# Router top-2 selection on the Vector engine split into four parts spread over more slots of the attention pipeline

A Trainium2 kernel in raw Bass, reviewed for correctness before it was run.

## The reference

~~~python
import numpy as np
import jax
import jax.numpy as jnp
def _softmax(x, axis=-1):
    return jax.nn.softmax(x, axis=axis)
def _gelu(x):
    return jax.nn.gelu(x, approximate=True)
def _silu(x):
    return jax.nn.silu(x)
def _sigmoid(x):
    return jax.nn.sigmoid(x)
def _layernorm(x, axis=-1, eps=1e-05):
    m = jnp.mean(x, axis=axis, keepdims=True)
    v = jnp.var(x, axis=axis, keepdims=True)
    return (x - m) / jnp.sqrt(v + eps)
def _scatter_add(tgt, idx, src, axis=0):
    return tgt.at[idx].add(src)
def _segment_sum(src, seg, n):
    return jax.ops.segment_sum(src, seg, n)
kernel_name = 'mk_xattn_ffn_d1_seqx_r4_842b16'
def setup_inputs(seed: int=0):
    np.random.seed(seed)
    _w = jnp.asarray
    def _rec_inputs():
        import jax
        import jax.numpy as jnp
        _rk = jax.random.key(seed)
        x = -0.0002928 + 1 * jax.random.normal(jax.random.fold_in(_rk, 1), (8, 512, 256), jnp.float32)
        _lenS = 512 - jax.random.randint(jax.random.fold_in(_rk, 7), (8,), 0, max(1, 512 // 4) + 1, jnp.int32)
        _lenS2 = 512 - jax.random.randint(jax.random.fold_in(_rk, 8), (8,), 0, max(1, 512 // 4) + 1, jnp.int32)
        _ctx_1024P = jax.random.normal(jax.random.fold_in(_rk, 11), (8, 16, 256), jnp.float32)
        _ctx_1024c = jax.random.dirichlet(jax.random.fold_in(_rk, 511), 0.3 * jnp.ones((16,), jnp.float32), (8, 512))
        _ctx_1024t = jnp.einsum('bsk,bkd->bsd', _ctx_1024c, _ctx_1024P)
        _ctx_1024t = _ctx_1024t * jax.lax.rsqrt(jnp.mean(jnp.square(_ctx_1024t)) + 1e-12) * 0.953939
        ctx_1024 = -1.39393e-06 + 0.999914 * (_ctx_1024t + 0.3 * jax.random.normal(jax.random.fold_in(_rk, 611), (8, 512, 256), jnp.float32))
        return (x, ctx_1024)
    x, ctx_1024 = _rec_inputs()
    def _L0_xattn_setup():
        import jax, jax.numpy as jnp
        import numpy as np
        D_MODEL = 256
        NUM_HEADS = 16
        D_HEAD = D_MODEL // NUM_HEADS
        def _split_heads(x):
            B, L, _ = x.shape
            return x.reshape(B, L, NUM_HEADS, D_HEAD).transpose(0, 2, 1, 3)
        key = jax.random.key(seed)
        ks = jax.random.split(key, 10)
        B, L = (2, 512)
        s = 1.0 / np.sqrt(D_MODEL)
        inp = {'x_q': jax.random.normal(ks[0], (B, L, D_MODEL), jnp.float32), 'x_kv': jax.random.normal(ks[1], (B, L, D_MODEL), jnp.float32), 'wq': jax.random.normal(ks[2], (D_MODEL, D_MODEL), jnp.float32) * s, 'bq': jnp.zeros((D_MODEL,), jnp.float32), 'wk': jax.random.normal(ks[3], (D_MODEL, D_MODEL), jnp.float32) * s, 'bk': jnp.zeros((D_MODEL,), jnp.float32), 'wv': jax.random.normal(ks[4], (D_MODEL, D_MODEL), jnp.float32) * s, 'bv': jnp.zeros((D_MODEL,), jnp.float32), 'wo': jax.random.normal(ks[5], (D_MODEL, D_MODEL), jnp.float32) * s, 'bo': jnp.zeros((D_MODEL,), jnp.float32)}
        return inp
    _L0_xattn_all = _L0_xattn_setup()
    _L0_xattn_in = {k: v for k, v in _L0_xattn_all.items() if k in ('wq', 'bq', 'wk', 'bk', 'wv', 'bv', 'wo', 'bo')}
    del _L0_xattn_all
    def _L0_ffn_setup():
        import jax, jax.numpy as jnp
        import numpy as np
        B, S, D, H, E, K = (4, 512, 256, 512, 8, 2)
        TEMP = 5.0
        EPS = 1e-09
        key = jax.random.key(seed)
        k_x, k_wg, k_w1, k_w2 = jax.random.split(key, 4)
        scale = 0.02
        return {'x': jax.random.normal(k_x, (B, S, D), dtype=jnp.float32), 'Wg': jax.random.normal(k_wg, (D, E), dtype=jnp.float32) * scale, 'bg': jnp.zeros((E,), dtype=jnp.float32), 'W1': jax.random.normal(k_w1, (E, D, H), dtype=jnp.float32) * scale, 'b1': jnp.zeros((E, H), dtype=jnp.float32), 'W2': jax.random.normal(k_w2, (E, H, D), dtype=jnp.float32) * scale, 'b2': jnp.zeros((E, D), dtype=jnp.float32)}
    _L0_ffn_all = _L0_ffn_setup()
    _L0_ffn_in = {k: v for k, v in _L0_ffn_all.items() if k in ('Wg', 'bg', 'W1', 'b1', 'W2', 'b2')}
    del _L0_ffn_all
    return {'x': x, 'ctx_1024': ctx_1024, 'L0_xattn_wq': _L0_xattn_in['wq'], 'L0_xattn_bq': _L0_xattn_in['bq'], 'L0_xattn_wk': _L0_xattn_in['wk'], 'L0_xattn_bk': _L0_xattn_in['bk'], 'L0_xattn_wv': _L0_xattn_in['wv'], 'L0_xattn_bv': _L0_xattn_in['bv'], 'L0_xattn_wo': _L0_xattn_in['wo'], 'L0_xattn_bo': _L0_xattn_in['bo'], 'L0_ffn_Wg': _L0_ffn_in['Wg'], 'L0_ffn_bg': _L0_ffn_in['bg'], 'L0_ffn_W1': _L0_ffn_in['W1'], 'L0_ffn_b1': _L0_ffn_in['b1'], 'L0_ffn_W2': _L0_ffn_in['W2'], 'L0_ffn_b2': _L0_ffn_in['b2']}
def reference(x, ctx_1024, L0_xattn_wq, L0_xattn_bq, L0_xattn_wk, L0_xattn_bk, L0_xattn_wv, L0_xattn_bv, L0_xattn_wo, L0_xattn_bo, L0_ffn_Wg, L0_ffn_bg, L0_ffn_W1, L0_ffn_b1, L0_ffn_W2, L0_ffn_b2):
    import jax
    import jax.numpy as jnp
    def _L0_xattn_ref(x_q, x_kv, wq, bq, wk, bk, wv, bv, wo, bo):
        import jax, jax.numpy as jnp
        import numpy as np
        D_MODEL = 256
        NUM_HEADS = 16
        D_HEAD = D_MODEL // NUM_HEADS
        def _split_heads(x):
            B, L, _ = x.shape
            return x.reshape(B, L, NUM_HEADS, D_HEAD).transpose(0, 2, 1, 3)
        q = _split_heads(x_q @ wq.T + bq)
        k = _split_heads(x_kv @ wk.T + bk)
        v = _split_heads(x_kv @ wv.T + bv)
        scale = 1.0 / jnp.sqrt(jnp.asarray(D_HEAD, q.dtype))
        scores = jnp.einsum('bhqd,bhkd->bhqk', q, k) * scale
        attn = jax.nn.softmax(scores, axis=-1)
        out = jnp.einsum('bhqk,bhkd->bhqd', attn, v)
        B, H, Lq, Dh = out.shape
        out = out.transpose(0, 2, 1, 3).reshape(B, Lq, H * Dh)
        return out @ wo.T + bo
    def _L0_ffn_ref(x, Wg, bg, W1, b1, W2, b2):
        import jax, jax.numpy as jnp
        import numpy as np
        B, S, D, H, E, K = (4, 512, 256, 512, 8, 2)
        TEMP = 5.0
        EPS = 1e-09
        logits = jnp.einsum('bsd,de->bse', x, Wg) + bg
        probs = jax.nn.softmax(logits / TEMP, axis=-1)
        vals, idx = jax.lax.top_k(probs, K)
        onehot = jax.nn.one_hot(idx, E, dtype=x.dtype)
        mask = jnp.einsum('bske,bsk->bse', onehot, vals)
        gates = mask / (jnp.sum(mask, axis=-1, keepdims=True) + EPS)
        h = jax.nn.gelu(jnp.einsum('bsd,edh->besh', x, W1) + b1[None, :, None, :], approximate=False)
        out = jnp.einsum('besh,ehd->besd', h, W2) + b2[None, :, None, :]
        y = jnp.einsum('bse,besd->bsd', gates, out)
        return y
    x = x + _L0_xattn_ref(_layernorm(x, axis=-1), ctx_1024, L0_xattn_wq, L0_xattn_bq, L0_xattn_wk, L0_xattn_bk, L0_xattn_wv, L0_xattn_bv, L0_xattn_wo, L0_xattn_bo)
    x = x + _L0_ffn_ref(_layernorm(x, axis=-1), L0_ffn_Wg, L0_ffn_bg, L0_ffn_W1, L0_ffn_b1, L0_ffn_W2, L0_ffn_b2)
    return x
_drawn_inputs = setup_inputs
def setup_inputs(seed=0):
    import zlib
    import numpy as np
    out = dict(_drawn_inputs(seed))
    spreads = {'L0_xattn_bq': (0.0, 0.353),
     'L0_xattn_bk': (0.0, 0.8),
     'L0_xattn_bv': (0.0, 0.1),
     'L0_xattn_bo': (0.0, 0.1),
     'L0_ffn_bg': (0.0, 0.1),
     'L0_ffn_b1': (0.0, 0.515),
     'L0_ffn_b2': (0.0, 0.1)}
    factors = {}
    for name, (base, spread) in spreads.items():
        noise = np.random.default_rng([zlib.crc32(name.encode()), seed]).standard_normal(out[name].shape)
        drawn = base * np.exp(spread * noise) if base else spread * noise
        out[name] = jnp.asarray(drawn.astype(out[name].dtype))
    for name, factor in factors.items():
        out[name] = (out[name] * factor).astype(out[name].dtype)
    return out
~~~

## The kernel before

This version passed the check below.

Parts that the change does not touch are left out, as marked.

~~~python
from contextlib import ExitStack
import concourse.bass as bass
import concourse.mybir as mybir
from concourse.alu_op_type import AluOpType as ALU
ACT = mybir.ActivationFunctionType
AX = mybir.AxisListType
F32 = mybir.dt.float32
F32R = mybir.dt.float32r
BF16 = mybir.dt.bfloat16
I32 = mybir.dt.int32
P = 128
B, S, D = 8, 512, 256
H, DH = 16, 16
NT = S // P
DC = D // P
HPG = 4
NG = H // HPG
HPF = P // DH
EPS = 1e-5
SCALE = DH ** -0.5
HALF = 64
PARTS = 3
ROW_M = 3 * DH
SLOTS = NT * HPG
PREP = {(0, 0): "CT0", (0, 2): "CT1", (0, 10): "K0", (0, 12): "XT0", (0, 14): "XT1", (1, 0): "Q0",
        (2, 0): "K1", (2, 2): "Q1", (3, 12): "V0", (3, 14): "V1"}
POST = {(1, 2): "AT0", (1, 4): "AT1", (1, 11): "OP0", (1, 13): "OP1", (2, 10): "XG0", (2, 12): "XG1",
        (2, 14): "LG0", (2, 15): "LG1", (3, 0): "LG2", (3, 1): "LG3", (3, 10): "PX"}
EACH = {(0, 5): "MT", (0, 7): "OT", (1, 6): "MT", (1, 8): "OT", (2, 5): "MT", (2, 7): "OT", (3, 5): "MT", (3, 7): "OT"}
LN = {(0, 0): "stats0", (0, 2): "stats1", (0, 4): "sums", (0, 8): "apply0", (0, 10): "apply1", (0, 14): "bias"}
LN2 = {(1, 12): "stats0", (1, 14): "stats1", (2, 0): "sums", (2, 4): "apply0", (2, 6): "apply1"}
ROUTE_EXP, ROUTE_TOP, ROUTE_GATES = (3, 2), (3, 3), (3, 7)
E, TOPK, HID = 8, 2, 512
HC = HID // P
TEMP, GATE_EPS = 5.0, 1e-9
TOKENS = B * S
CAP = TOKENS + P
ROWS = E * CAP + P
GATE0, TOKEN, ROW_W = D, D + E, D + E + 1
NO_TOKEN = 1 << 20
TILES = -(-(TOKENS * TOPK // P + E - 1) // 8) * 8
RING = 4
AHEAD = 8
def settle(eng, passed):
    eng.sem_inc(passed, 1)
class Chain:
    def __init__(self, eng, sem, length, n):
        self.eng, self.sem, self.length, self.base, self.k = eng, sem, length, length * n, 0
    def link(self, instruction):
        self.k += 1
        instruction.then_inc(self.sem, 1)
        self.eng.wait_ge(self.sem, self.base + self.k)
    def end(self):
        assert self.k == self.length, (self.k, self.length)
def schedule(g, s, prep, post, first):
    out = []
    if EACH.get((g, s)) == "MT" and (prep or g < NG - 1):
        out.append("MT")
    if EACH.get((g, s)) == "OT" and not (first and g == 0):
        out.append("OT")
    if prep and (g, s) in PREP:
        out.append(PREP[g, s])
    if post and (g, s) in POST:
        out.append(POST[g, s])
    return out
def build(nc, x, ctx_kv, wqT, bq, wkT, bk, wvT, bv, woT, bo, wg, bg, w1, b1, w2, b2, out):
    with ExitStack() as stack:
        def sb(name, shape, dt=F32):
            return stack.enter_context(nc.sbuf_tensor(name, shape, dt))
        def sem(name):
            return stack.enter_context(nc.semaphore(name))
        with ExitStack() as unsplit:
            x_all = unsplit.enter_context(nc.sbuf_tensor("x_all", [P, B * NT, D], F32))
            w1_sb = unsplit.enter_context(nc.sbuf_tensor("w1_sb", [P, E, DC, HID], F32))
# ... lines 75 to 80 left out
        region = sb("region", [P, E])
        rank = sb("rank", [P, E])
        tile_no = sb("tile_no", [P, TILES])
        part_no = sb("part_no", [P, 1])
# ... lines 85 to 88 left out
        ld = sb("ld", [P, NT, E])
        ex = sb("ex", [P, NT, E])
        pr = sb("pr", [P, NT, E])
        eq = sb("eq", [P, NT, E])
        sc = sb("sc", [P, NT, E])
        oh = [sb(f"oh{k}", [P, NT, E]) for k in range(TOPK)]
        rest = sb("rest", [P, NT, E])
        chosen = sb("chosen", [P, NT, E], BF16)
        gated = sb("gated", [P, NT, E])
        row_of = sb("row_of", [P, NT, E])
        row_k = sb("row_k", [P, NT, E])
        lmax = sb("lmax", [P, NT])
        esum = sb("esum", [P, NT])
        erec = sb("erec", [P, NT])
        top = [sb(f"top{k}", [P, NT]) for k in range(TOPK)]
        smax = sb("smax", [P, NT])
        gsum = sb("gsum", [P, NT])
        grec = sb("grec", [P, NT])
        rows = sb("rows", [P, TOPK, NT], I32)
        batch_n = sb("batch_n", [P, E])
        seen = sb("seen", [P, E], BF16)
# ... lines 110 to 129 left out
        with ExitStack() as attention:
            def att(name, shape, dt=F32):
                return attention.enter_context(nc.sbuf_tensor(name, shape, dt))
# ... lines 133 to 180 left out
        ps_max = [stack.enter_context(nc.psum_tensor(f"ps_max{n}", [P, 2, S], F32)) for n in range(2)]
        ps_st = [stack.enter_context(nc.psum_tensor(f"ps_st{n}", [P, S], F32)) for n in range(2)]
        ps_pv = stack.enter_context(nc.psum_tensor("ps_pv", [P, S], F32))
        ps_x = stack.enter_context(nc.psum_tensor("ps_x", [P, S], F32))
# ... lines 185 to 187 left out
        q_dram = nc.dram_tensor("q_dram", (B, 2, PARTS * DH, 2, 2, 2, S), F32).ap()
        k_dram = nc.dram_tensor("k_dram", (B, 2, PARTS * DH, 2, 2, 2, S), F32).ap()
        xs_dram = nc.dram_tensor("xs_dram", (ROWS, ROW_W), F32).ap()
        x_tiles = x.rearrange("(n p) d -> p n d", p=P)
        kv_tiles = ctx_kv.rearrange("(n p) d -> p n d", p=P)
        out_tiles = out.rearrange("(n p) d -> p n d", p=P)
        names = ["XT0", "XT1", "CT0", "CT1", "Q0", "K0", "Q1", "K1", "V0", "V1", "MT", "OT",
                 "AT0", "AT1", "OP0", "OP1", "XG0", "XG1", "LG", "PX", "CN"]
        full = {n: sem(f"full_{n}") for n in names}
        done = {n: sem(f"done_{n}") for n in names}
        weights_in = sem("weights_in")
        x0_in, x_in, kv_in = sem("x0_in"), sem("x_in"), sem("kv_in")
        ones_set, ident_set, bq_scaled = sem("ones_set"), sem("ident_set"), sem("bq_scaled")
        ones_in = sem("ones_in")
        max_full, max_free = sem("max_full"), sem("max_free")
        st_full, exp_done = sem("st_full"), sem("exp_done")
        pv_done, o_out = sem("pv_done"), sem("o_out")
        split_done = sem("split_done")
        q_stored, k_stored = sem("q_stored"), sem("k_stored")
        stack_in = [sem(f"stack_in{g}") for g in range(NG)]
        m_in = [sem(f"m_in{g}") for g in range(NG)]
        v_in = sem("v_in")
        stats_done, rstd_done, xn_done = sem("stats_done"), sem("rstd_done"), sem("xn_done")
        ln_chain, ot_chain, pool_chain = sem("ln_chain"), sem("ot_chain"), sem("pool_chain")
        bo_added = sem("bo_added")
        out_done = sem("out_done")
        pool_const = sem("pool_const")
        passed_dve, passed_pool, passed_sp = sem("passed_dve"), sem("passed_pool"), sem("passed_sp")
        ln2_chain, ln2_stats, rstd2_done, xg_done = sem("ln2_chain"), sem("ln2_stats"), sem("rstd2_done"), sem("xg_done")
        ga_chain, gb_chain, gg_chain = sem("ga_chain"), sem("gb_chain"), sem("gg_chain")
        gc_chain, tab_chain = sem("gc_chain"), sem("tab_chain")
        exp_in, exp_out = sem("exp_in"), sem("exp_out")
        gated_done, gates_done = sem("gated_done"), sem("gates_done")
        chosen_done, rows_done, token_chain = sem("chosen_done"), sem("rows_done"), sem("token_chain")
        scattered, padded, dummy_in = sem("scattered"), sem("padded"), sem("dummy_in")
        pad_rows_done, tab_done = sem("pad_rows_done"), sem("tab_done")
        w1_in, w2_in, b12_in = sem("w1_in"), sem("w2_in"), sem("b12_in")
        xs_in = [sem(f"xs_in{k}") for k in range(AHEAD)]
        w2_last, w_hi_done, w_split = sem("w2_last"), sem("w_hi_done"), sem("w_split")
        need_done, need_chain = sem("need_done"), sem("need_chain")
        f_xt, f_xt_hi, f_xt_out = sem("f_xt"), sem("f_xt_hi"), sem("f_xt_out")
        f_h, f_h_out, f_gelu = sem("f_h"), sem("f_h_out"), sem("f_gelu")
        f_ht, f_ht_hi, f_ht_out = sem("f_ht"), sem("f_ht_hi"), sem("f_ht_out")
        f_y, f_y_out, f_scaled = sem("f_y"), sem("f_y_out"), sem("f_scaled")
        f_added = [sem(f"f_added{k}") for k in range(RING)]
        block = stack.enter_context(nc.Block())
        @block.sync
        def _(sp):
            def load_kv(b):
                if not (isinstance(b, int) and b == 0):
                    sp.wait_ge(full["CT1"], b)
                sp.dma_start(kv[:], kv_tiles[:, bass.ds(b * NT, NT), :]).then_inc(kv_in, 16)
            def load_stack(b, g, first=False):
                if not first:
                    sp.wait_ge(st_full, SLOTS * (NG * (b - 1) + g) + SLOTS)
                    sp.wait_ge(max_full, (SLOTS // 2) * (NG * (b - 1) + g) + SLOTS // 2)
                for dst, src, stored in ((k_st, k_dram, k_stored), (q_st, q_dram, q_stored)):
                    sp.wait_ge(stored, 16 * PARTS * (2 * b + g // 2 + 1))
                    settle(sp, passed_sp)
                    for h in range(2):
                        sp.dma_start(dst[HALF * h:HALF * h + ROW_M, 2 * g:2 * g + 2, :].bitcast(F32),
                                     src[bass.ds(b, 1), g // 2, :, g % 2, :, h, :].rearrange("o d r s -> (o d) r s")
                                     ).then_inc(stack_in[g], 16)
                        if dst is q_st:
                            sp.dma_start(q_st[HALF * h + ROW_M:HALF * h + ROW_M + 1, 2 * g:2 * g + 2, :].bitcast(F32).rearrange("o r (c d) -> o (r c) d", d=D),
                                         pad[0:1, 0:D].unsqueeze(1).to_broadcast([1, 2 * S // D, D])).then_inc(stack_in[g], 16)
            def store_parts(b, f):
                for n, dram, order, stored in ((1, k_dram, (qk_hi, qk_lo, qk_hi), k_stored), (0, q_dram, (qk_hi, qk_hi, qk_lo), q_stored)):
                    sp.wait_ge(split_done, 4 * (2 * b + f) + 2 * (2 - n))
                    settle(sp, passed_sp)
                    for part, src in enumerate(order):
                        sp.dma_start(dram[bass.ds(b, 1), f, part * DH:(part + 1) * DH].rearrange("o d g r h s -> (o d g r h) s"),
                                     src[:, n, :].bitcast(F32)).then_inc(stored, 16)
            def put_max(v_b, g):
# ... lines 262 to 271 left out
            def load_w2(e, last=False):
                sp.wait_ge(out_done, 16 * (e + 1))
                sp.wait_ge(xg_done, NT * (e + 1))
                sp.dma_start(x_all[:, bass.ds(e * NT, NT), :],
                             w2[bass.ds(e, 1)].rearrange("o (c p) d -> p (o c) d", p=P)).then_inc(w2_last if last else w2_in, 16)
            def body(i, prep, post, first=False):
                if prep:
                    load_kv(i + 1)
# ... lines 280 to 289 left out
                if prep:
                    store_parts(i + 1, 1)
                if post:
                    store_out(i - 1)
                if prep:
                    load_stack(i + 1, 2)
                    put_max(i + 1, 0)
                if post:
                    load_w2(i - 1)
            sp.dma_start(x_all[:, 0:NT, :], x_tiles[:, 0:NT, :]).then_inc(x0_in, 16)
# ... lines 300 to 335 left out
            sp.wait_ge(dummy_in, 16)
            sp.wait_ge(scattered, 16 * TOPK * NT * B)
            sp.wait_ge(padded, 16 * E)
            def load_rows(j0, q=0, first=False):
# ... lines 340 to 349 left out
        def _(pool):
# ... lines 351 to 375 left out
            pool.wait_ge(pool_const, 10)
            nc.gpsimd.tensor_scalar(region[:], region[:], 8.0, None, ALU.mult).then_inc(pool_const, 1)
            nc.gpsimd.memset(pad[:, TOKEN:TOKEN + 1].bitcast(I32), NO_TOKEN).then_inc(pool_const, 1)
            def ln2(b):
# ... lines 380 to 401 left out
            def place_v(b, g):
# ... lines 403 to 407 left out
                nc.gpsimd.tensor_copy(
                    v_aug[:, :, HPG * g:HPG * (g + 1), 0:DH],
                    v_flat[:, :, P // 2 * g:P // 2 * (g + 1)].rearrange("p t (h d) -> p t h d", d=DH)).then_inc(v_in, 1)
            def body(i, prep, post, first=False):
                if prep:
                    ln(i + 1)
# ... lines 414 to 448 left out
            def add_out(j0, q=0, first=False):
                for k in range(AHEAD):
# ... lines 451 to 459 left out
                    pool.indirect_dma_start(
                        out=out, out_offset=bass.IndirectOffsetOnAxis(ap=xs[:, k, TOKEN:TOKEN + 1].bitcast(I32), axis=0),
                        in_=y_sb[:, k % RING, :], in_offset=None, bounds_check=token_bound, oob_is_err=False,
                        compute_op=ALU.add).then_inc(f_added[k % RING], 16)
            add_out(0, first=True)
            with pool.Fori(1, TILES // AHEAD) as q:
# ... lines 466 to 469 left out
        def _(act):
# ... lines 471 to 473 left out
            def misc(name, b, u, g):
                kind, n = name[:2], name[2:]
                if kind == "XT" or kind == "CT":
                    act.wait_ge(full[name], b + 1)
                    if not (isinstance(b, int) and b == 0):
                        act.wait_ge(full["Q1" if kind == "XT" else "V1"], b)
                    dst = (xnT if kind == "XT" else kvT)[:, int(n), :]
                    nc.scalar.copy(dst, ps_x[:]).then_inc(done[name], 1)
# ... lines 482 to 510 left out
            def route_exp(b):
                act.wait_ge(exp_in, b + 1)
                nc.scalar.activation(ex[:], ld[:], ACT.Exp, scale=1.0 / TEMP).then_inc(exp_out, 1)
            def take_o(u):
                act.wait_ge(pv_done, NT * (u + 1))
                if not (isinstance(u, int) and u == 0):
                    act.wait_ge(full["OT"], u)
                nc.scalar.copy(oT[:], ps_pv[:]).then_inc(o_out, 1)
            def body(i, prep, post, first=False):
                for g in range(NG):
                    u = NG * i + g
# ... lines 522 to 599 left out
        def _(dve):
            def reduce_max(v, g, pair):
# ... lines 602 to 604 left out
                nc.vector.tensor_reduce(negm[:, g % 2, pair // 2, 2 * (pair % 2):2 * (pair % 2) + 2],
                                        ps_max[pair % 2][:], AX.X, ALU.max, negate=True).then_inc(max_free, 1)
            def x_tile(b, t):
                return x_all[:, bass.ds(b * NT + t, 1), :].rearrange("p o d -> p (o d)")
            def ln(part, b):
                if part[:5] == "stats":
                    n = int(part[5])
                    if n == 0:
                        if isinstance(b, int) and b == 0:
                            dve.wait_ge(x0_in, 16)
                        else:
                            dve.wait_ge(x_in, 16)
                    for t in (2 * n, 2 * n + 1):
                        last = nc.vector.bn_stats(stats[:, t, :], x_tile(b, t))
                    last.then_inc(ln_chain, 1)
                elif part == "sums":
                    dve.wait_ge(ln_chain, 3 * b + 2)
                    settle(dve, passed_dve)
                    for t in range(NT):
                        last = nc.vector.bn_aggr(mv[:, t, :], stats[:, t, :])
                    last.then_inc(ln_chain, 1)
                    dve.wait_ge(ln_chain, 3 * b + 3)
                    nc.vector.tensor_scalar(veps[:], mv[:, :, 1], EPS, None, ALU.add).then_inc(stats_done, 1)
                elif part[:5] == "apply":
                    n = int(part[5])
                    if n == 0:
                        dve.wait_ge(rstd_done, b + 1)
                        if not (isinstance(b, int) and b == 0):
                            dve.wait_ge(full["XT1"], b)
                    for t in (2 * n, 2 * n + 1):
                        nc.vector.tensor_scalar(xn[:, t, :], x_tile(b, t), mv[:, t, 0:1], rstd[:, t:t + 1],
                                                ALU.subtract, ALU.mult).then_inc(xn_done, 1)
                else:
                    add_bo(b)
            def add_bo(b):
                dve.wait_ge(xn_done, NT * (b + 1))
                xs = x_all[:, bass.ds(b * NT, NT), :]
                nc.vector.tensor_tensor(xs, xs, bo_sb[:].unsqueeze(1).to_broadcast([P, NT, D]), ALU.add).then_inc(bo_added, 1)
            def misc(name, b, g):
                if name[0] == "V":
                    n = int(name[1])
                    dve.wait_ge(full[name], b + 1)
                    if not (isinstance(b, int) and b == 0):
                        dve.wait_ge(v_in, NG * b)
                    nc.vector.tensor_tensor(v_flat[:, 2 * n:2 * n + 2, :],
                                            ps_x[:].rearrange("p (t d) -> p t d", d=D),
                                            bv_sb[:].unsqueeze(1).to_broadcast([P, 2, D]), ALU.add).then_inc(done[name], 1)
                elif name == "OT":
                    n = NG * b + g
                    dve.wait_ge(full["OT"], n + 1)
                    if g == 0 and not (isinstance(b, int) and b == 0):
                        dve.wait_ge(full["AT1"], b)
                    o = ps_x[:].rearrange("p (t h e) -> p t h e", t=NT, h=HPG)
                    c = Chain(dve, ot_chain, 1, n)
                    c.link(nc.vector.reciprocal(rden[:].rearrange("p (t h) -> p t h", h=HPG), o[:, :, :, DH]))
                    c.end()
                    nc.vector.tensor_tensor(
                        attn[:, :, HPG * DH * g:HPG * DH * (g + 1)].rearrange("p t (h d) -> p t h d", d=DH),
                        o[:, :, :, 0:DH],
                        rden[:].rearrange("p (t h) -> p t h", h=HPG).unsqueeze(3).to_broadcast([P, NT, HPG, DH]),
                        ALU.mult).then_inc(done["OT"], 1)
                elif name == "LG3":
                    route_logits(b)
                elif name == "PX":
                    route_rows(b)
                elif name[:2] == "OP":
                    n = int(name[2])
                    dve.wait_ge(full[name], b + 1)
                    dve.wait_ge(bo_added, b + 1)
                    xs = x_all[:, bass.ds(b * NT + 2 * n, 2), :]
                    nc.vector.tensor_tensor(xs, xs, ps_x[:].rearrange("p (t d) -> p t d", d=D), ALU.add).then_inc(done[name], 1)
            def ln2(part, b):
                if part[:5] == "stats":
                    n = int(part[5])
                    dve.wait_ge(done["OP0" if n == 0 else "OP1"], b + 1)
                    settle(dve, passed_dve)
                    for t in (2 * n, 2 * n + 1):
                        last = nc.vector.bn_stats(stats2[:, t, :], x_tile(b, t))
                    last.then_inc(ln2_chain, 1)
                elif part == "sums":
                    dve.wait_ge(ln2_chain, 3 * b + 2)
                    settle(dve, passed_dve)
                    for t in range(NT):
                        last = nc.vector.bn_aggr(mv2[:, t, :], stats2[:, t, :])
                    last.then_inc(ln2_chain, 1)
                    dve.wait_ge(ln2_chain, 3 * b + 3)
                    nc.vector.tensor_scalar(veps2[:], mv2[:, :, 1], EPS, None, ALU.add).then_inc(ln2_stats, 1)
                else:
                    n = int(part[5])
                    if n == 0:
                        dve.wait_ge(rstd2_done, b + 1)
                        if not (isinstance(b, int) and b == 0):
                            dve.wait_ge(scattered, 16 * TOPK * NT * b)
                            dve.wait_ge(full["XG1"], b)
                            dve.wait_ge(token_chain, 2 * b)
                        else:
                            dve.wait_ge(pool_const, 12)
                        nc.vector.tensor_copy(xg[:, :, TOKEN].bitcast(I32), token[:]).then_inc(token_chain, 1)
                    for t in (2 * n, 2 * n + 1):
                        nc.vector.tensor_scalar(xg[:, t, 0:D], x_tile(b, t), mv2[:, t, 0:1], rstd2[:, t:t + 1],
                                                ALU.subtract, ALU.mult).then_inc(xg_done, 1)
                    if n == 1:
                        dve.wait_ge(token_chain, 2 * b + 1)
                        nc.vector.tensor_scalar(token[:], token[:], float(S), None, ALU.add).then_inc(token_chain, 1)
            def over(ap):
                return ap.unsqueeze(2).to_broadcast([P, NT, E])
            def over_tiles(ap):
                return ap.unsqueeze(1).to_broadcast([P, NT, E])
            def route_logits(b):
                if not (isinstance(b, int) and b == 0):
                    dve.wait_ge(exp_out, b)
                dve.wait_ge(full["LG"], b + 1)
                nc.vector.tensor_tensor(lg[:], ps_x[:, 0:NT * E].rearrange("p (t e) -> p t e", e=E), over_tiles(bg_sb[:]),
                                        ALU.add).then_inc(done["LG"], 1)
                dve.wait_ge(done["LG"], b + 1)
                c = Chain(dve, ga_chain, 1, b)
                c.link(nc.vector.tensor_reduce(lmax[:], lg[:], AX.X, ALU.max))
                c.end()
                nc.vector.tensor_tensor(ld[:], lg[:], over(lmax[:]), ALU.subtract).then_inc(exp_in, 1)
            def route_top(b):
                v = nc.vector
                dve.wait_ge(exp_out, b + 1)
                c = Chain(dve, gb_chain, 14, b)
                c.link(v.tensor_reduce(esum[:], ex[:], AX.X, ALU.add))
                c.link(v.reciprocal(erec[:], esum[:]))
                c.link(v.tensor_tensor(pr[:], ex[:], over(erec[:]), ALU.mult))
                left = pr
                for k in range(TOPK):
                    c.link(v.tensor_reduce(top[k][:], left[:], AX.X, ALU.max))
                    c.link(v.tensor_tensor(eq[:], left[:], over(top[k][:]), ALU.is_equal))
                    c.link(v.tensor_tensor(sc[:], eq[:], over_tiles(rank[:]), ALU.mult))
                    c.link(v.tensor_reduce(smax[:], sc[:], AX.X, ALU.max))
                    c.link(v.tensor_tensor(oh[k][:], sc[:], over(smax[:]), ALU.is_equal))
                    if k == 0:
                        c.link(v.scalar_tensor_tensor(rest[:], oh[0][:], -2.0, pr[:], ALU.mult, ALU.add))
                        left = rest
                v.tensor_tensor(chosen[:], oh[0][:], oh[1][:], ALU.add).then_inc(chosen_done, 1)
                assert c.k == 14, c.k
            def route_gates(b):
                v = nc.vector
                c = Chain(dve, gg_chain, 2, b)
                c.link(v.scalar_tensor_tensor(gsum[:], top[0][:], GATE_EPS, top[1][:], ALU.add, ALU.add))
                c.link(v.reciprocal(grec[:], gsum[:]))
                dve.wait_ge(chosen_done, b + 1)
                v.tensor_tensor(gated[:], pr[:], chosen[:], ALU.mult).then_inc(gated_done, 1)
                dve.wait_ge(gated_done, b + 1)
                v.tensor_tensor(xg[:, :, GATE0:GATE0 + E], gated[:], over(grec[:]), ALU.mult).then_inc(gates_done, 1)
                c.end()
            def route_rows(b):
                v = nc.vector
                dve.wait_ge(full["PX"], b + 1)
                dve.wait_ge(gates_done, b + 1)
                v.tensor_tensor(row_of[:], ps_x[:, 0:NT * E].rearrange("p (t e) -> p t e", e=E), over_tiles(region[:]),
                                ALU.add).then_inc(done["PX"], 1)
                dve.wait_ge(done["PX"], b + 1)
                c = Chain(dve, gc_chain, 6, b)
                for k in range(TOPK):
                    c.link(v.tensor_tensor(row_k[:], row_of[:], oh[k][:], ALU.mult))
                    with nc.allow_low_precision(reason="integers below 2**24"):
                        c.link(v.tensor_reduce(rows[:, k, :], row_k[:], AX.X, ALU.add))
                c.link(v.tensor_reduce(batch_n[:], chosen[:].rearrange("p t e -> p e t"), AX.X, ALU.add))
                c.link(v.tensor_tensor(seen[:], seen[:], batch_n[:], ALU.add))
                c.end()
                dve.sem_inc(rows_done, 1)
            def body(i, prep, post, first=False):
                for g in range(NG):
                    u = NG * i + g
                    for s in range(SLOTS):
                        if s % 2 and (prep or g < 2):
                            reduce_max(u + 2, (g + 2) % NG, s // 2)
                        if prep and (g, s) in LN:
                            ln(LN[g, s], i + 1)
                        if post and (g, s) in LN2:
                            ln2(LN2[g, s], i - 1)
                        if post and (g, s) == ROUTE_TOP:
                            route_top(i - 1)
                        if post and (g, s) == ROUTE_GATES:
                            route_gates(i - 1)
                        for name in schedule(g, s, prep, post, first):
                            if name == "OT":
                                misc(name, i if g else i - 1, (g - 1) % NG)
                            elif name in PREP.values():
                                misc(name, i + 1, g)
                            elif name in POST.values():
                                misc(name, i - 1, g)
            for part in LN.values():
                if part == "bias":
                    dve.wait_ge(weights_in, 16 * 10)
                ln(part, 0)
            misc("V0", 0, 0)
            misc("V1", 0, 0)
            for v in range(2):
                for pair in range(SLOTS // 2):
                    reduce_max(v, v, pair)
            body(0, True, False, True)
            body(1, True, True)
            with dve.Fori(2, B - 1) as i:
                body(i, True, True)
            body(B - 1, False, True)
            for name, g in (("OT", 3), ("OP0", 0), ("OP1", 0)):
                misc(name, B - 1, g)
            for part in LN2.values():
                ln2(part, B - 1)
            def low_w1(e):
                dve.wait_ge(w_hi_done, e + 1)
                nc.vector.tensor_tensor(w1_lo[:, e], w1_sb[:, e], w1_hi[:, e].bitcast(F32),
                                        ALU.subtract).then_inc(w_split, 1)
            def low_w2(e):
                dve.wait_ge(w_hi_done, E + e + 1)
                x = x_all[:, e * NT:(e + 1) * NT, :]
                nc.vector.tensor_tensor(w2_lo[:, e], x, w2_hi[:, e].bitcast(F32), ALU.subtract).then_inc(w_split, 1)
            for e in range(E // 2):
                low_w1(e)
            route_logits(B - 1)
            route_top(B - 1)
            route_gates(B - 1)
            route_rows(B - 1)
            v = nc.vector
            dve.wait_ge(full["CN"], 1)
            c = Chain(dve, tab_chain, 15, 0)
            c.link(v.tensor_copy(counts[:], ps_x[:, 0:E]))
            c.link(v.tensor_tensor(ends[:], counts[:], region[:], ALU.add))
            v.tensor_scalar(pad_rows[:], ends[:], part_no[:, 0:1], None, ALU.add).then_inc(pad_rows_done, 1)
            c.link(v.tensor_scalar(n_up[:], counts[:], float(P - 1), None, ALU.add))
            c.link(v.tensor_scalar(n_sh[:], n_up[:], P.bit_length() - 1, None, ALU.arith_shift_right))
            c.link(v.tensor_copy(n_tiles[:], n_sh[:]))
            dve.wait_ge(pad_rows_done, 1)
            c.link(v.tensor_tensor_scan(ends[:], ones_e[:], n_tiles[:], 0.0, ALU.mult, ALU.add))
            tiles = tile_no[:].unsqueeze(2).to_broadcast([P, TILES, E])
            c.link(v.tensor_tensor(past[:], tiles, ends[:].unsqueeze(1).to_broadcast([P, TILES, E]), ALU.is_ge))
            c.link(v.tensor_tensor(past_n[:], past[:], n_tiles[:].unsqueeze(1).to_broadcast([P, TILES, E]), ALU.mult))
            c.link(v.tensor_reduce(e_of[:], past[:], AX.X, ALU.add))
            c.link(v.tensor_reduce(first_of[:], past_n[:], AX.X, ALU.add))
            c.link(v.tensor_scalar(e_tab[:], e_of[:], float(E - 1), None, ALU.min))
            c.link(v.tensor_scalar(live[:], e_of[:], float(E), float(P), ALU.is_lt, ALU.mult))
            for r in range(RING):
                v.tensor_scalar(need_up[:, :, r], first_of[:], float(RING - 1 - r), None, ALU.add).then_inc(need_chain, 1)
            dve.wait_ge(need_chain, RING)
            c.link(v.tensor_tensor(first_of[:], tile_no[:], first_of[:], ALU.subtract))
            c.link(v.tensor_tensor(first_of[:], first_of[:], live[:], ALU.mult))
            c.link(v.scalar_tensor_tensor(row_tab[:], e_of[:], float(CAP), first_of[:], ALU.mult, ALU.add))
            assert c.k == 15, c.k
            dve.sem_inc(tab_done, 1)
            v.tensor_scalar(need_sh[:], need_up[:], RING.bit_length() - 1, None, ALU.arith_shift_right).then_inc(need_chain, 1)
            dve.wait_ge(need_chain, RING + 1)
            v.tensor_scalar(need[:], need_sh[:], 1.0, 16.0, ALU.max, ALU.mult).then_inc(need_done, 1)
            for e in range(E // 2, E):
                low_w1(e)
# ... lines 853 to 865 left out
            def take_h(j, k, two, e):
# ... lines 867 to 869 left out
                v.tensor_tensor(h_pre[:, k % 2, :], ps_h[k % 2],
                                b1_sb[:, bass.ds(e, 1), :].rearrange("p o h -> p (o h)"), ALU.add).then_inc(f_h_out, 1)
            def take_y(j, k, two, q, e):
                dve.wait_ge(f_y, j + 1)
                if two:
                    dve.wait_ge(f_scaled, j - 1)
                v.tensor_tensor(y_raw[:, k % 2, :], ps_y[k % 2][:, 0:D],
                                b2_sb[:, bass.ds(e, 1), :].rearrange("p o h -> p (o h)"), ALU.add).then_inc(f_y_out, 1)
                dve.wait_ge(f_y_out, j + 1)
                if not (isinstance(q, int) and AHEAD * q + k < RING):
                    dve.wait_ge(f_added[k % RING], 16 * (AHEAD // RING * q + k // RING))
                v.tensor_scalar(y_sb[:, k % RING, :], y_raw[:, k % 2, :],
                                xs[:, k % AHEAD, bass.ds(e + GATE0, 1)], None, ALU.mult).then_inc(f_scaled, 1)
            def experts(j0, q, first=False, last=False):
                e = {1: expert_of(j0 + 1), 0: expert_of(j0)}
# ... lines 885 to 907 left out
        def _(pe):
            last = [None]
            def claim(name, value):
                if last[0] is not None:
                    pe.wait_ge(done[last[0][0]], last[0][1])
                last[0] = (name, value)
            def score(b, g, qt, j):
                lo, pr = HALF * (j % 2), 2 * g + j // 2
                pair = (HPG * qt + j) // 2
                v = NG * b + g
                if j == 0 and qt == 0:
                    pe.wait_ge(stack_in[g], 16 * 6 * (b + 1))
                if j % 2 == 0 and not (isinstance(v, int) and v == 0 and pair < 2):
                    pe.wait_ge(max_free, (SLOTS // 2) * v + pair - 1)
                mm = nc.tensor.matmul(ps_max[pair % 2][:, j % 2, :], q_st[lo:lo + HALF, pr, qt * P:(qt + 1) * P],
                                      k_st[lo:lo + HALF, pr, :], start=True, stop=True)
                if j % 2:
                    mm.then_inc(max_full, 1)
            def score_t(u, b, g, kt, j, first):
                lo, pr = HALF * (j % 2), 2 * g + j // 2
                s = HPG * kt + j
                if s == 0:
                    pe.wait_ge(m_in[g], 64 * (b + 1))
                if not (first and s < 2):
                    pe.wait_ge(exp_done, SLOTS * u + s - 1)
                nc.tensor.matmul(ps_st[s % 2][:], k_st[lo:lo + HALF, pr, kt * P:(kt + 1) * P],
                                 q_st[lo:lo + HALF, pr, :], start=True, stop=True).then_inc(st_full, 1)
            def pv(u, b, g, kt):
                pe.wait_ge(exp_done, SLOTS * u + HPG * (kt + 1))
# ... lines 937 to 944 left out
            def misc(name, b, u, g):
# ... lines 946 to 963 left out
                elif name[0] == "V" or name[:2] == "OP":
                    w, act_t = (wv_sb, kvT) if name[0] == "V" else (wo_sb, attnT)
                    n = int(name[-1])
                    claim(name, b + 1)
                    pe.wait_ge(done["CT1" if name[0] == "V" else "AT1"], b + 1)
                    for h in range(2):
                        for c in range(DC):
# ... lines 971 to 981 left out
                elif name == "PX":
                    claim(name, b + 1)
                    pe.wait_ge(chosen_done, b + 1)
                    for t in range(NT):
                        terms = [(before, chosen[:, t, :])] + [(ones_bf, chosen[:, r, :]) for r in range(t)] + [(ones_bf, seen[:])]
# ... lines 987 to 1005 left out
            def logits(b, t, c):
# ... lines 1007 to 1011 left out
                if (t, c) == (NT - 1, DC - 1):
                    mm.then_inc(full["LG"], 1)
            def body(i, prep, post, first=False):
                for g in range(NG):
                    u = NG * i + g
# ... lines 1017 to 1128 left out
INPUTS = ["x", "ctx_1024", "L0_xattn_wq", "L0_xattn_bq", "L0_xattn_wk", "L0_xattn_bk", "L0_xattn_wv", "L0_xattn_bv",
          "L0_xattn_wo", "L0_xattn_bo", "L0_ffn_Wg", "L0_ffn_bg", "L0_ffn_W1", "L0_ffn_b1", "L0_ffn_W2", "L0_ffn_b2"]
def kernel(**inputs):
# ... lines 1132 to 1136 left out
    for name in INPUTS:
# ... lines 1138 to 1145 left out
        args.append(nc.dram_tensor(f"in_{name}", a.shape, mybir.dt.from_np(a.dtype), kind="ExternalInput").ap())
    out = nc.dram_tensor("out_0", (TOKENS, D), F32, kind="ExternalOutput").ap()
# ... lines 1148 to 1151 left out
~~~

## The change

The router's softmax and top-2 selection ran as one 14-link block of dependent Vector instructions in slot (3, 3), which held back the score reductions behind it. The change cuts that block into `softmax`, `first` and `second`, moves `gates` one slot later, and places the four by a `ROUTE` table at (3, 3), (3, 4), (3, 6) and (3, 8). Each selection part gets its own chain semaphore, and the helpers `largest` and `lowest` hold the steps the two selections share. Arithmetic, buffers and the handshakes with the other engines are meant to stay the same.

~~~diff
--- before.py
+++ after.py
@@ -28,9 +28,10 @@
         (2, 14): "LG0", (2, 15): "LG1", (3, 0): "LG2", (3, 1): "LG3", (3, 10): "PX"}
 EACH = {(0, 5): "MT", (0, 7): "OT", (1, 6): "MT", (1, 8): "OT", (2, 5): "MT", (2, 7): "OT", (3, 5): "MT", (3, 7): "OT"}
 LN = {(0, 0): "stats0", (0, 2): "stats1", (0, 4): "sums", (0, 8): "apply0", (0, 10): "apply1", (0, 14): "bias"}
 LN2 = {(1, 12): "stats0", (1, 14): "stats1", (2, 0): "sums", (2, 4): "apply0", (2, 6): "apply1"}
-ROUTE_EXP, ROUTE_TOP, ROUTE_GATES = (3, 2), (3, 3), (3, 7)
+ROUTE_EXP = (3, 2)
+ROUTE = {(3, 3): "softmax", (3, 4): "first", (3, 6): "second", (3, 8): "gates"}
 E, TOPK, HID = 8, 2, 512
 HC = HID // P
 TEMP, GATE_EPS = 5.0, 1e-9
 TOKENS = B * S
@@ -213,9 +214,10 @@
         out_done = sem("out_done")
         pool_const = sem("pool_const")
         passed_dve, passed_pool, passed_sp = sem("passed_dve"), sem("passed_pool"), sem("passed_sp")
         ln2_chain, ln2_stats, rstd2_done, xg_done = sem("ln2_chain"), sem("ln2_stats"), sem("rstd2_done"), sem("xg_done")
-        ga_chain, gb_chain, gg_chain = sem("ga_chain"), sem("gb_chain"), sem("gg_chain")
+        ga_chain, gg_chain = sem("ga_chain"), sem("gg_chain")
+        soft_chain, first_chain, second_chain = sem("soft_chain"), sem("first_chain"), sem("second_chain")
         gc_chain, tab_chain = sem("gc_chain"), sem("tab_chain")
         exp_in, exp_out = sem("exp_in"), sem("exp_out")
         gated_done, gates_done = sem("gated_done"), sem("gates_done")
         chosen_done, rows_done, token_chain = sem("chosen_done"), sem("rows_done"), sem("token_chain")
@@ -720,27 +722,39 @@
                 c = Chain(dve, ga_chain, 1, b)
                 c.link(nc.vector.tensor_reduce(lmax[:], lg[:], AX.X, ALU.max))
                 c.end()
                 nc.vector.tensor_tensor(ld[:], lg[:], over(lmax[:]), ALU.subtract).then_inc(exp_in, 1)
-            def route_top(b):
+            def largest(c, left):
+                k = 0 if left is pr else 1
+                c.link(nc.vector.tensor_reduce(top[k][:], left[:], AX.X, ALU.max))
+                c.link(nc.vector.tensor_tensor(eq[:], left[:], over(top[k][:]), ALU.is_equal))
+            def lowest(c, k):
+                c.link(nc.vector.tensor_tensor(sc[:], eq[:], over_tiles(rank[:]), ALU.mult))
+                c.link(nc.vector.tensor_reduce(smax[:], sc[:], AX.X, ALU.max))
+                c.link(nc.vector.tensor_tensor(oh[k][:], sc[:], over(smax[:]), ALU.is_equal))
+            def route(part, b):
                 v = nc.vector
-                dve.wait_ge(exp_out, b + 1)
-                c = Chain(dve, gb_chain, 14, b)
-                c.link(v.tensor_reduce(esum[:], ex[:], AX.X, ALU.add))
-                c.link(v.reciprocal(erec[:], esum[:]))
-                c.link(v.tensor_tensor(pr[:], ex[:], over(erec[:]), ALU.mult))
-                left = pr
-                for k in range(TOPK):
-                    c.link(v.tensor_reduce(top[k][:], left[:], AX.X, ALU.max))
-                    c.link(v.tensor_tensor(eq[:], left[:], over(top[k][:]), ALU.is_equal))
-                    c.link(v.tensor_tensor(sc[:], eq[:], over_tiles(rank[:]), ALU.mult))
-                    c.link(v.tensor_reduce(smax[:], sc[:], AX.X, ALU.max))
-                    c.link(v.tensor_tensor(oh[k][:], sc[:], over(smax[:]), ALU.is_equal))
-                    if k == 0:
-                        c.link(v.scalar_tensor_tensor(rest[:], oh[0][:], -2.0, pr[:], ALU.mult, ALU.add))
-                        left = rest
-                v.tensor_tensor(chosen[:], oh[0][:], oh[1][:], ALU.add).then_inc(chosen_done, 1)
-                assert c.k == 14, c.k
+                if part == "softmax":
+                    dve.wait_ge(exp_out, b + 1)
+                    c = Chain(dve, soft_chain, 5, b)
+                    c.link(v.tensor_reduce(esum[:], ex[:], AX.X, ALU.add))
+                    c.link(v.reciprocal(erec[:], esum[:]))
+                    c.link(v.tensor_tensor(pr[:], ex[:], over(erec[:]), ALU.mult))
+                    largest(c, pr)
+                    c.end()
+                elif part == "first":
+                    c = Chain(dve, first_chain, 4, b)
+                    lowest(c, 0)
+                    c.link(v.scalar_tensor_tensor(rest[:], oh[0][:], -2.0, pr[:], ALU.mult, ALU.add))
+                    c.end()
+                elif part == "second":
+                    c = Chain(dve, second_chain, 5, b)
+                    largest(c, rest)
+                    lowest(c, 1)
+                    c.end()
+                    v.tensor_tensor(chosen[:], oh[0][:], oh[1][:], ALU.add).then_inc(chosen_done, 1)
+                else:
+                    route_gates(b)
             def route_gates(b):
                 v = nc.vector
                 c = Chain(dve, gg_chain, 2, b)
                 c.link(v.scalar_tensor_tensor(gsum[:], top[0][:], GATE_EPS, top[1][:], ALU.add, ALU.add))
@@ -775,12 +789,10 @@
                         if prep and (g, s) in LN:
                             ln(LN[g, s], i + 1)
                         if post and (g, s) in LN2:
                             ln2(LN2[g, s], i - 1)
-                        if post and (g, s) == ROUTE_TOP:
-                            route_top(i - 1)
-                        if post and (g, s) == ROUTE_GATES:
-                            route_gates(i - 1)
+                        if post and (g, s) in ROUTE:
+                            route(ROUTE[g, s], i - 1)
                         for name in schedule(g, s, prep, post, first):
                             if name == "OT":
                                 misc(name, i if g else i - 1, (g - 1) % NG)
                             elif name in PREP.values():
@@ -815,10 +827,10 @@
                 nc.vector.tensor_tensor(w2_lo[:, e], x, w2_hi[:, e].bitcast(F32), ALU.subtract).then_inc(w_split, 1)
             for e in range(E // 2):
                 low_w1(e)
             route_logits(B - 1)
-            route_top(B - 1)
-            route_gates(B - 1)
+            for part in ROUTE.values():
+                route(part, B - 1)
             route_rows(B - 1)
             v = nc.vector
             dve.wait_ge(full["CN"], 1)
             c = Chain(dve, tab_chain, 15, 0)
~~~

## The check

The check is the build for the chip, then a run in the instruction-level simulator with its race detector on. The run must end, and the outputs must be finite and agree with the reference within bounds. The ways it can end:

A. it passes
B. a data race: two accesses to the same memory (SBUF, PSUM or DRAM) that nothing orders, a PSUM bank conflict among them
C. a semaphore race: a wait that different increments can meet, or an increment or clear that is not ordered with a wait and can change what the wait sees
D. deadlock or hang: instructions wait on each other for ever, whether the build finds the cycle, the simulator stops, or the run times out
E. NaN or inf turns up in an output or on the way
F. wrong values: finite, but they differ from the reference by more than the check allows
G. a read of memory that was never written or still holds another tile's data, or an access out of bounds
H. the build refuses the kernel: no space, an operand or instruction that the hardware rules do not allow, or a check of the builder such as low-precision accumulation
I. the chip stops the program with an error

## The review, before the run

**Chain counts.** `softmax` links `esum`, `erec`, `pr` and the two steps of `largest`, which makes 5. `first` links the three steps of `lowest` plus `rest`, which makes 4. `second` links 2 + 3 = 5. These match `Chain(dve, soft_chain, 5, b)`, `first_chain, 4` and `second_chain, 5`, and `c.end()` asserts each one. The total is still 14.

**Trips.** `body(1)` handles b = 0, the loop handles b = 1 to B-3, `body(B - 1)` handles B-2, and the tail handles B-1. Every part therefore runs exactly once per b, in order. The bases 5b, 4b and 5b continue without a gap, and the largest value is 40. One semaphore goes and three come. The visible total is about 135 of the 256 on the core, of which some are reserved.

**Order inside the Vector engine.** The Trainium skill's page on VectorE says a same-engine read after write needs a semaphore, so each boundary between parts matters.
- `softmax` to `first`: no Vector instruction lies between (3, 3) and (3, 4), because `MT` is not handled there and slot 4 is even. The wait for `soft_chain` 5b+5 stands directly before `sc`, which reads `eq`.
- `first` to `second`: with `prep`, the `reduce_max` of slot 5 lies between. The wait for `first_chain` 4b+4 comes before that reduction, and the read of `rest` comes after it. The wait still precedes the reader in one in-order stream.
- The old code already relied on such inheritance. In the tail, `gsum` followed `chosen` with no wait of its own and read `top[1]`, and `need_up` for r = 1 to 3 did the same with `first_of`.
- `second` to `chosen`: the wait for 5b+5 is directly in front, and `oh[0]` was already waited for before `rest`.
- Reuse of `eq`, `sc` and `smax` in `second`: their readers in `first` finished before the 4b+4 wait passed.
- `gates` at (3, 8) reads `top`, `pr` and `chosen`. All are covered by earlier waits or by `dve.wait_ge(chosen_done, b + 1)`.

**Other engines.** PE reads `chosen` for `PX` at (3, 10) after `pe.wait_ge(chosen_done, b + 1)`. The increment moves from (3, 3) to (3, 6), still ahead of slot 10. `claim` already makes PE wait there for the previous user of `ps_x`, the `OT` that the Vector engine finishes at (3, 7), so the later `chosen` adds no new cycle. The reduction at slot 5 needs only earlier scores. `gates_done` at (3, 8) still precedes `route_rows` at (3, 10), which waits for it.

ACT overwrites `ex` only after the next `exp_in`. The Vector engine issues that after the links of `softmax` have been waited for. `chosen` is overwritten only after `full["PX"]` of the previous batch was waited for in `route_rows`.

**Interleaving with `OT`.** `OT` at (3, 7) now runs before `gates`. It touches `ps_x`, `rden` and `attn`, and `gates` touches none of them. No PSUM access is added.

**Python scope.** `left is pr` compares against the same enclosing tensor that the old code used, so `k` is 0 for `pr` and 1 for `rest`. `route_gates` is defined later but called only afterwards. `ROUTE.values()` keeps insertion order, so the tail runs softmax, first, second, gates. The removed names have no visible remaining use.

**Numerics.** Operations, operands and order are identical, including the -2 mask and the tie rule through `rank`. Shapes and dtypes do not change, and every tensor is written before its first read.

**Least trust.** The `rest` hand-over across the slot-5 `reduce_max` is the weakest place. Elsewhere the author adds `settle` after an own-semaphore wait when several instructions depend on it, and here there is none. If the race detector bound that wait to the reduction alone, it would report `rest`. The unguarded `gsum` and `need_up` reads that already passed argue against this.

Chances: A 87%, B 6%, C 2%, D 2%, E 0.5%, F 1%, G 0.5%, H 1%, I 0%.

Forecast: A.

## The result

The version passed the check.

## Why

The split holds because the chain of each of the three selection parts ends on a wait for its own last link, `gates` waits for `chosen_done`, and the Vector engine runs its stream in order. `Chain.link` puts `self.eng.wait_ge(self.sem, self.base + self.k)` right after each instruction. Every later instruction therefore comes after that wait, whether it stands next to it or two slots away.

**The hand-over of `rest`.** `first` ends at (3, 4) with the link that writes `rest`, followed by the wait for `first_chain` at 4b + 4. `second` reads `rest` at (3, 6). In trips with `prep`, the `reduce_max` of slot 5 stands between, and it touches `negm` and `ps_max` only.

The version before already had this shape and passed. It wrote and waited for `top[1]` at (3, 3), in trips with `prep` ran the reductions of slots 5 and 7, and then read `top[1]` in `gsum` at (3, 7). The check therefore accepts a wait that other Vector instructions separate from the reader.

**The hand-over of `eq`.** `softmax` ends with `eq` at (3, 3) and the wait for `soft_chain` at 5b + 5. `first` reads `eq` at (3, 4). Slot 4 is even and has no other entry that the Vector engine handles, so nothing stands between.

**The counts.** The chains have 5, 4 and 5 links, matching the lengths given, and `c.end()` asserts them. Each part runs once per batch for b = 0 to 7, so the bases 5b, 4b and 5b leave no gap. A length larger than the number of links would trip the assert. Keeping one shared `gb_chain` with these three short lengths would have broken the waits, since each part would start from a base that ignores the other parts' increments (not run).

**`chosen` against the Tensor engine.** The increment of `chosen_done` moves from (3, 3) to (3, 6). PE reads `chosen` for `PX` after `pe.wait_ge(chosen_done, b + 1)`. On the Vector engine, (3, 6) still precedes `route_rows` at (3, 10), which waits for `full["PX"]`. With `second` placed at (3, 9) or later and `gates` left at (3, 8), the wait in `gates` for `chosen_done` would stand ahead of the instruction in the Vector engine's own stream that raises it (not run).

**`gates` against `route_rows`.** `route_rows` waits for `gates_done` at b + 1, and `gates` at (3, 8) issues it earlier. Past slot 10 the engine would wait for itself (not run).

**Buffers used twice.** `eq`, `sc` and `smax` are written again in `second` only after the 4b + 4 wait. That wait covers `rest`, the last link after all their readers. `chosen` is written again only after `route_rows` of the previous batch waited for `full["PX"]`.

**The tail.** `for part in ROUTE.values()` gives softmax, first, second, gates in the order written. With `gates` ahead of `second`, the wait for `chosen_done` would never be met (not run).

Operations and operands are the same as before, so the numbers had no reason to move.

The pass does not show whether the spreading saves time. It also does not show which single wait the check would have missed, since no run leaves one out.

## On a chip

The Trainium skill's page on VectorE says that a same-engine read after write without a semaphore can return stale data, and the visible code puts a completion wait before each such read in the changed parts. No chip run is shown, so the gain in time and the behaviour under real engine timing stay open.

## The review in hindsight

The forecast was right. What decided it was following each boundary between parts: "The wait for `first_chain` 4b+4 comes before that reduction, and the read of `rest` comes after it." Together with the 5, 4, 5 count, and with `chosen` at (3, 6) and `gates` at (3, 8) both ahead of `route_rows` at (3, 10), this closes the race and the deadlock.

One real weakness lies in the supporting precedent. The review argued from the tail, where `gsum` follows `chosen`, and from `need_up`. A closer match was printed in the old loop: `ROUTE_TOP` at (3, 3) and `ROUTE_GATES` at (3, 7), with the reductions of slots 5 and 7 between the wait for `top[1]` and its read in `gsum`. That is the same pattern as `rest` across slot 5, in code that had passed. Citing it would have nearly closed the doubt behind the 6% for B.

## What to carry to other kernels

When a block of dependent instructions on the Vector engine is cut up and spread out, check at each cut that, for every write that a later part reads or overwrites and every read of a buffer that it overwrites, a completion wait or an explicit drain stands before that later access in the engine's stream. Recount each new chain's length and base over every trip, the tail included. Then check that every increment that moved later still comes before the first wait in the same engine that depends on it, directly or through another engine. Look in the version that passed for a place with the same pattern, since it shows what the check accepts.
